# A change to a kernel

A Trainium2 kernel in raw Bass. Each change is traced through the code before it is run; then its result is given, and at the end why.

## The inputs

From the reference program:

~~~python
kernel_name = 'mk_adj_preln_d2_adj_r2_72ab54'
_drawn_inputs = setup_inputs
def setup_inputs(seed: int=0):
    np.random.seed(seed)
    _w = jnp.asarray
    def _rec_inputs():
        import jax
        import jax.numpy as jnp
        _gk = jax.random.key(seed)
        x = -0.0002928 + 1 * jax.random.normal(jax.random.fold_in(_gk, 1), (4096, 256), jnp.float32)
        _a = jax.random.bernoulli(jax.random.fold_in(_gk, 2), 0.00195312, (4096, 4096))
        adj = _a.astype(jnp.int32)
        return (x, adj)
    x, adj = _rec_inputs()
    def _L0_gnn_setup():
        import jax, jax.numpy as jnp
        import numpy as np
        N, D_IN, D_OUT = (4096, 256, 256)
        key = jax.random.key(seed)
        ks = jax.random.split(key, 8)
        scale_in = 1.0 / np.sqrt(D_IN)
        scale_cat = 1.0 / np.sqrt(2 * D_OUT)
        return {'x': jax.random.normal(ks[0], (N, D_IN), dtype=jnp.float32), 'adj': jax.random.randint(ks[1], (N, N), 0, 2, dtype=jnp.int32), 'W_self': jax.random.uniform(ks[2], (D_IN, D_OUT), jnp.float32, -scale_in, scale_in), 'b_self': jax.random.uniform(ks[3], (D_OUT,), jnp.float32, -scale_in, scale_in), 'W_nb': jax.random.uniform(ks[4], (D_IN, D_OUT), jnp.float32, -scale_in, scale_in), 'b_nb': jax.random.uniform(ks[5], (D_OUT,), jnp.float32, -scale_in, scale_in), 'W_comb': jax.random.uniform(ks[6], (2 * D_OUT, D_OUT), jnp.float32, -scale_cat, scale_cat), 'b_comb': jax.random.uniform(ks[7], (D_OUT,), jnp.float32, -scale_cat, scale_cat)}
    _L0_gnn_all = _L0_gnn_setup()
    _L0_gnn_in = {k: v for k, v in _L0_gnn_all.items() if k in ('W_self', 'b_self', 'W_nb', 'b_nb', 'W_comb', 'b_comb')}
    del _L0_gnn_all
    def _L1_gnn_setup():
        import jax, jax.numpy as jnp
        import numpy as np
        NEG_SLOPE = 0.2
        N, IN_DIM, OUT_DIM, N_HEADS = (2048, 256, 256, 4)
        D_K = OUT_DIM // N_HEADS
        key = jax.random.key(seed)
        k1, k2, k3, k4, k5 = jax.random.split(key, 5)
        H = jax.random.normal(k1, (N, IN_DIM), dtype=jnp.float32)
        A = jax.random.randint(k2, (N, N), 0, 2, dtype=jnp.int32)
        W = jax.random.normal(k3, (IN_DIM, OUT_DIM), dtype=jnp.float32) * (1.0 / np.sqrt(IN_DIM))
        a_l = jax.random.normal(k4, (N_HEADS, D_K), dtype=jnp.float32) * 0.1
        a_r = jax.random.normal(k5, (N_HEADS, D_K), dtype=jnp.float32) * 0.1
        return {'H': H, 'A': A, 'W': W, 'a_l': a_l, 'a_r': a_r}
    _L1_gnn_all = _L1_gnn_setup()
    _L1_gnn_in = {k: v for k, v in _L1_gnn_all.items() if k in ('W', 'a_l', 'a_r')}
    del _L1_gnn_all
    return {'x': x, 'adj': adj, 'L0_gnn_W_self': _L0_gnn_in['W_self'], 'L0_gnn_b_self': _L0_gnn_in['b_self'], 'L0_gnn_W_nb': _L0_gnn_in['W_nb'], 'L0_gnn_b_nb': _L0_gnn_in['b_nb'], 'L0_gnn_W_comb': _L0_gnn_in['W_comb'], 'L0_gnn_b_comb': _L0_gnn_in['b_comb'], 'L1_gnn_W': _L1_gnn_in['W'], 'L1_gnn_a_l': _L1_gnn_in['a_l'], 'L1_gnn_a_r': _L1_gnn_in['a_r']}
def setup_inputs(seed=0):
    import zlib
    import numpy as np
    out = dict(_drawn_inputs(seed))
    spreads = {}
    factors = {'L0_gnn_b_self': 5.646, 'L0_gnn_b_nb': 5.091, 'L0_gnn_b_comb': 3.1, 'L1_gnn_a_l': 3.606}
    for name, (base, spread) in spreads.items():
        noise = np.random.default_rng([zlib.crc32(name.encode()), seed]).standard_normal(out[name].shape)
        drawn = base * np.exp(spread * noise) if base else spread * noise
        out[name] = jnp.asarray(drawn.astype(out[name].dtype))
    for name, factor in factors.items():
        out[name] = (out[name] * factor).astype(out[name].dtype)
    return out
~~~

## The kernel

This version passes the check below. Parts that the changes do not touch are left out, as marked.

~~~python
from contextlib import ExitStack
import concourse.bass as bass
from concourse import mybir
F32 = mybir.dt.float32
F16 = mybir.dt.float16
BF16 = mybir.dt.bfloat16
F8 = mybir.dt.float8e4
I32 = mybir.dt.int32
I8 = mybir.dt.int8
U8 = mybir.dt.uint8
U16 = mybir.dt.uint16
ALU = mybir.AluOpType
ACT = mybir.ActivationFunctionType
AX_X = mybir.AxisListType.X
P = 128
N = 4096
D = 256
H = 4
DK = D // H
NK = N // (2 * P)
NT = 2 * NK
ONE = 0xB8
# ... lines 23 to 25 left out
GSCALE = 16.0
# ... lines 27 to 29 left out
DV = DK + 1
STRIP = 1024
NS = N // STRIP
NJ = STRIP // P
# ... lines 34 to 40 stand in the diff
PR = 4
def build(nc, x, adj, W_self, b_self, W_nb, b_nb, W_comb, b_comb, W, a_l, a_r, out):
    own_d = nc.dram_tensor("own_scratch", (NK, P, 2 * D), F32, kind="Internal").ap()
    x1_d = nc.dram_tensor("x1_scratch", (NT, P, D), F32, kind="Internal").ap()
    wh_d = nc.dram_tensor("wh_scratch", (NT, P, D), F32, kind="Internal").ap()
    s_d = nc.dram_tensor("s_scratch", (NG, STRIP), F32, kind="Internal").ap()
# ... lines 47 to 57 stand in the diff
    with ExitStack() as ctx:
        def sb(name, shape, dt):
            return ctx.enter_context(nc.sbuf_tensor(name, shape, dt))
        def psum(name, shape, dt):
            return ctx.enter_context(nc.psum_tensor(name, shape, dt))
        def sem(name):
            return ctx.enter_context(nc.semaphore(name))
        def early(k, at, n):
            return mask[:, k, N // 2 + 2 * at:N // 2 + 2 * (at + n)].bitcast(F32)
        mask = sb("mask", [P, NK, N], U16)
        mask32 = mask[:, :, :].bitcast(I32)
        sr = sb("sr", [P, NT, 3 * H], F32)
# ... lines 70 to 77 stand in the diff
        wc = early(2, 0, 4 * D).rearrange("p (c d) -> p c d", c=4)
# ... lines 79 to 84 left out
        diagf = early(5, 2 * D, 2 * P).rearrange("p (e n) -> p e n", e=2)
        bcol = early(5, 2 * D + 2 * P, 4)
        xin = early(6, 0, 4 * D).rearrange("p (b d) -> p b d", b=2)
# ... lines 88 to 95 left out
        shift = early(13, 64, 2)
# ... lines 97 to 108 stand in the diff
        h1T = late[:, 4 * D:6 * D].bitcast(F16).rearrange("p (e h d) -> p e h d", e=2, h=2)
        wh = late[:, 6 * D:8 * D].rearrange("p (e d) -> p e d", e=2)
        wext = late[:, 8 * D:8 * D + 2 * E1].bitcast(F16).rearrange("p (h c n) -> p h c n", h=2, c=2)
        stats1 = sb("stats1", [P, 6], F32)
        mv1 = sb("mv1", [P, 2], F32)
        std1 = sb("std1", [P, 1], F32)
        rstd1 = sb("rstd1", [P, 1], F32)
# ... lines 116 to 120 left out
        at = NT * 2 * VBLK
# ... lines 122 to 126 left out
        spare = g_flat[:, at:NT * 2 * D].bitcast(F32)
        def by_head(i):
# ... lines 129 to 138 stand in the diff
        total = late[:, 0:NJ * VBLK].rearrange("p (j n) -> p j n", j=NJ)
# ... lines 140 to 153 stand in the diff
        waits_passed = sem("waits_passed")
# ... lines 155 to 159 left out
        consts = sem("consts")
# ... lines 161 to 167 left out
        x_in = [sem(f"x_in{i}") for i in range(2)]
# ... lines 169 to 177 left out
        high_ready = sem("high_ready")
# ... lines 179 to 191 stand in the diff
        x1m_ready = sem("x1m_ready")
# ... lines 193 to 205 left out
        late_out = sem("late_out")
# ... lines 207 to 212 left out
        sT_ready = sem("sT_ready")
        s_row_ready = sem("s_row_ready")
        s_out = sem("s_out")
# ... lines 216 to 240 left out
        y_ready = sem("y_ready")
        stored = sem("stored")
        def wait_pair(eng, gr, q):
# ... lines 244 to 247 left out
            if q < NQ - 1:
# ... lines 249 to 262 stand in the diff
                                 ).then_inc(bias_in, 16)
            sp.dma_start(bcomb, b_comb.rearrange("(a d) -> a d", a=1).partition_broadcast(P)
                         .rearrange("p a d -> p (a d)")).then_inc(bias_in, 16)
            sp.dma_start(w_raw[:, :, 0:D], W.rearrange("(c p) d -> p c d", p=P)).then_inc(watt_in, 16)
# ... lines 267 to 296 stand in the diff
            for e in range(2):
                sp.wait_ge(wh_out[e], 16 * CH)
# ... lines 299 to 305 stand in the diff
            def load_s(gr):
                sp.dma_start(srow[gr % 2], s_d[gr:gr + 1, :].partition_broadcast(P)
                             .rearrange("p o n -> p (o n)")).then_inc(s_in[gr % 2], 16)
            def load_x1(gr):
                if gr:
                    sp.wait_ge(y_ready, gr)
                sp.dma_start(x1s[:, :, :], x1_v[gr % NS, gr // NS]).then_inc(x1_in, 16)
            def load_wh(h):
                sp.wait_ge(tmp_ready, 2 * PIECES.index((h, 0, 2 * CH)))
# ... lines 315 to 335 stand in the diff
            sp.wait_ge(wh_mm_ready, NT)
# ... lines 337 to 348 left out
            sp.wait_ge(stored, STORES * (NG + 1))
        @block.gpsimd
# ... lines 351 to 356 stand in the diff
            nc.gpsimd.affine_select(out=ident[:, :], in_=ident[:, :], compare_op=ALU.not_equal, fill=1.0,
                                    base=0, pattern=[[-1, P]], channel_multiplier=1).then_inc(consts, 1)
            for e in range(2):
                nc.gpsimd.affine_select(out=diagf[:, e, :], in_=diagf[:, e, :], compare_op=ALU.not_equal,
# ... lines 361 to 368 stand in the diff
                    pool.dma_start(own_d[bass.ds(i * 2 + b, 1)].rearrange("o p d -> p (o d)"),
# ... lines 370 to 387 stand in the diff
                               ).then_inc(x1_out[e], 16)
            def store_wh(t, e):
                pool.wait_ge(wh_ready, t + 1)
                pool.dma_start(wh_d[bass.ds(t, 1)].rearrange("o p d -> p (o d)"), wh[:, e, :]
# ... lines 392 to 415 stand in the diff
            store_wh(NT - 2, 0)
            pool.wait_ge(agg_ready, NT)
            nc.gpsimd.memset(whx[:, :, DK:DV], VSCALE).then_inc(ones_set, 1)
        @block.tensor
        def _(pe):
# ... lines 421 to 453 left out
            def products(k, b, e):
# ... lines 455 to 463 left out
                last.then_inc(mm_ready, 1)
# ... lines 465 to 467 left out
            with pe.Fori(0, NP2 - 1) as i:
                for b in range(2):
                    products(i * 2 + (b + 1), 1 - b, 0)
                    transposes(i * 2 + (b + 2), b)
# ... lines 472 to 502 stand in the diff
                if not isinstance(t, int) or t >= 1:
                    pe.wait_ge(h1T_copied, t)
                for c in range(2):
                    last = nc.tensor.transpose(ps_h[:, c * P:(c + 1) * P], h1[:, e, c * P:(c + 1) * P], ident[:, :])
                last.then_inc(h1T_ready, 1)
            def wh_product(t, e):
                pe.wait_ge(h1T_copied, t + 1)
                if not isinstance(t, int) or t >= 1:
                    pe.wait_ge(sr_ready, t)
                for c in range(2):
                    for hp, wp in ((0, 0), (0, 1), (1, 0)):
                        last = nc.tensor.matmul(ps_w[:, 0:E1], h1T[:, e, hp, c * P:(c + 1) * P],
# ... lines 515 to 539 stand in the diff
            nc.tensor.transpose(ps_r[0:H, 0:P], rmax[:, 1, :], ident[:, :]).then_inc(rT_ready, 1)
            pe.wait_ge(rtop_step, 2)
# ... lines 542 to 557 stand in the diff
                return last
            z32 = sgn.bitcast(I32)
            with pe.Fori(0, NG) as gr:
                for q in range(NQ):
                    pe.wait_ge(val_ready, gr // NS * NQ + (q + 1))
                    pe.wait_ge(z_ready, gr * NQ + (q + 1))
                    hold(pe, waits_passed)
                    for j in range(NJ):
                        if q == 0:
                            pe.wait_ge(plus_ready, gr * NJ + (j + 1))
                            hold(pe, waits_passed)
                        branch(q, j, 1, z32, ZR)
                    pe.wait_ge(pos_ready, gr * NQ + (q + 1))
                    hold(pe, waits_passed)
                    for j in range(NJ):
                        last = branch(q, j, 0, pos, PR)
                        if q == NQ - 1:
                            last.then_inc(pe_bank, 1)
                    if q < NQ - 1:
# ... lines 577 to 582 stand in the diff
                nc.scalar.activation(std, mv[:, :, 1], ACT.Sqrt, bias=eps[:, 0:1]).then_inc(std_ready, 1)
            def norm(k, b):
# ... lines 585 to 587 left out
                for e in range(2):
                    last = nc.scalar.activation(h[:, b, e * D:(e + 1) * D], xin[:, b, e * D:(e + 1) * D], ACT.Relu,
                                                bias=shift[:, e:e + 1], scale=rstd[:, e:e + 1])
                last.then_inc(h_ready, 1)
            def high_hT(k, b):
                act.wait_ge(hT_ready, k + 1)
                nc.scalar.activation(hT[0][:, b, :], ps_hT[b][:, :], ACT.Copy).then_inc(hT_high, 1)
# ... lines 595 to 601 stand in the diff
# ... lines 602 to 613 left out
            nc.scalar.activation(wext[:, 0, :, :], w_raw, ACT.Copy, scale=WSCALE).then_inc(ab_high, 1)
            with act.Fori(0, NP2 - 1) as i:
                for b in range(2):
# ... lines 617 to 619 left out
# ... lines 620 to 633 stand in the diff
                act.wait_ge(norm1_ready, t + 1)
                if not isinstance(t, int) or t >= 2:
# ... lines 636 to 638 left out
                nc.scalar.activation(x1[:, e, :], x1[:, e, :], ACT.Copy, bias=-1.0).then_inc(x1m_ready, 1)
            def high_h1T(t, e):
                act.wait_ge(h1T_ready, t + 1)
                nc.scalar.activation(h1T[:, e, 0, :], ps_h[:, 0:D], ACT.Copy).then_inc(h1T_high, 1)
            def copy_wh(t, e, k):
                act.wait_ge(wh_mm_ready, t + 1)
                if not isinstance(k, int) or k:
                    act.wait_ge(wh_out[e], k * 16)
# ... lines 647 to 667 stand in the diff
            with act.Fori(2, NK - 1) as k:
# ... lines 669 to 686 left out
            def read_minus(gr):
                for j in range(NJ):
                    act.wait_ge(pe_bank, gr * NJ + (j + 1))
# ... lines 690 to 695 left out
                    nc.scalar.activation(total[:, j, :], acc[j][:, VBLK:2 * VBLK], ACT.Copy,
# ... lines 697 to 702 stand in the diff
                nc.scalar.activation(ey[:, i * NJ // 2:(i + 1) * NJ // 2, :], y[:, i * NJ // 2:(i + 1) * NJ // 2, :],
# ... lines 704 to 717 left out
# ... lines 718 to 724 stand in the diff
# ... lines 725 to 731 left out
            for gr in range(1, NG):
                for q in range(NQ):
# ... lines 734 to 745 left out
                    if q == (7 if gr % NS == 0 else 5):
                        exps(gr - 1)
# ... lines 748 to 759 stand in the diff
                dve.wait_ge(dve_step, k * 2 + 1)
                if not isinstance(k, int) or k:
                    dve.wait_ge(h_ready, k)
                hold(dve, waits_passed)
                for e in range(2):
                    last = nc.vector.bn_aggr(mv[:, e, :], stats[:, e, :])
                last.then_inc(var_ready, 1)
# ... lines 767 to 776 left out
            def outputs(k, b, i):
                if not isinstance(i, int) or i:
                    dve.wait_ge(own_out[b], i * 16)
                for e in range(2):
                    bank = ps_mm[2 * b + e]
# ... lines 782 to 790 stand in the diff
# ... lines 791 to 793 left out
            nc.vector.tensor_copy(bwide, bcol.unsqueeze(2).to_broadcast([P, 4, P])).then_inc(bwide_ready, 1)
# ... lines 795 to 820 left out
            nc.vector.scalar_tensor_tensor(wext[:, 1, :, :], w_raw, WSCALE, wext[:, 0, :, :],
                                           ALU.mult, ALU.subtract).then_inc(ab_ready, 1)
            dve.wait_ge(ab_ready, 4)
            def two_pairs(i):
                for b in range(2):
                    variances(i * 2 + (b + 2), b, i + 1)
                    low_hT(i * 2 + (b + 1), 1 - b)
# ... lines 828 to 879 stand in the diff
                dve.wait_ge(h1T_high, t + 1)
# ... lines 881 to 911 stand in the diff
                if gr == NG:
# ... lines 913 to 931 left out
            def pos_of(gr, q):
# ... lines 933 to 940 stand in the diff
# ... lines 941 to 973 left out
            def sums(gr):
                dve.wait_ge(plus_ready, (gr + 2) * NJ)
                nc.vector.tensor_tensor(total[:, :, 0:DV], total[:, :, 0:DV], total[:, :, DV:VBLK], ALU.add
                                        ).then_inc(num_ready, 1)
            def denominators(gr):
                dve.wait_ge(num_ready, gr + 1)
                nc.vector.tensor_scalar(den[:, 0, :], total[:, :, DK], 1e-30, None, ALU.max).then_inc(den_step, 1)
                dve.wait_ge(den_step, gr * 2 + 1)
                nc.vector.reciprocal(den[:, 1, :], den[:, 0, :]).then_inc(den_step, 1)
            def divide(gr):
                dve.wait_ge(den_step, gr * 2 + 2)
                if gr:
                    dve.wait_ge(stored, gr * 32)
                else:
                    dve.wait_ge(x1_in, 16)
                nc.vector.tensor_tensor(y[:, :, :], total[:, :, 0:DK],
                                        den[:, 1, :].unsqueeze(2).to_broadcast([P, NJ, DK]), ALU.mult
# ... lines 991 to 996 left out
            def finish(gr):
                dve.wait_ge(add_step, gr + 1)
# ... lines 999 to 1012 stand in the diff
            nc.vector.tensor_reduce(rmax[:, 0, :], sr[:, 0:NT - 1, H:2 * H].rearrange("p t h -> p h t"), AX_X, ALU.max
# ... lines 1014 to 1129 left out
def hold(eng, waits_passed):
    eng.sem_inc(waits_passed, 1)
def dve_has(k, b):
    return b == 1 and k % 2 == 1
ASIGN = sum(not dve_has(k, b) for k in range(NK) for b in range(2))
# ... lines 1135 to 1140 stand in the diff
        "L0_gnn_b_comb", "L1_gnn_W", "L1_gnn_a_l", "L1_gnn_a_r"]
# ... lines 1142 to 1156 left out
~~~

## The check

Each version is built for the chip and then run in the instruction-level simulator with its race detector on. The run must end, and the outputs must be finite and agree with the reference within bounds. A version can fail by a data race, a semaphore race, a deadlock, NaN or inf, wrong values, a read of memory that it has not written, or a refusal by the build. The simulator fills memory that was never written with NaN and refuses most reads of bytes that still belong to an earlier tile. The race detector takes semaphore waits and drains, with what follows from them, as order. Queue order serves between TensorE's matmuls and transposes, except in the row-tile case below; on another engine it does not order a compute instruction's write after an earlier compute instruction's read, whatever the distance. It also counts as data races, when nothing orders them, two engines on one PSUM bank and 32-partition quadrant, reads included; two matmuls from different row tiles of one tiling mode into one bank and quadrant; and two Pool instructions in which different Q7 cores both read or both write the same 16 partitions, the cores being counted from each operand's start partition. A wait on an engine's compute instruction covers its earlier compute instructions. Most reads of SBUF or PSUM bytes last written under another tensor's name are refused, padding included.

## Change 1, to the kernel above

~~~diff
--- before.py
+++ after.py
@@ -34,7 +34,11 @@
 NG = H * NS
 VBLK = 2 * DV
 CH = 4
-STORES = 32
+UN = 4
+UP = P // UN
+STORES = 32 * UN
+GD = 2 * D + 2
+TURN = 11
 NCH = NK // CH
 NQ = NK // 2
 ZR = 8
@@ -47,11 +51,10 @@
     s0_d = nc.dram_tensor("s0_scratch", (1, STRIP), F32, kind="Internal").ap()
     x1_v = x1_d.rearrange("(s j) p (h d) -> s h p j d", j=NJ, h=H)
     wh_v = wh_d.rearrange("t p (h d) -> h p t d", h=H)
-    out_v = out.rearrange("(s k p e) (h d) -> s h e p k d", s=NS, p=P, e=2, h=H)
-    x_v = x.rearrange("(k p e) d -> k p (e d)", p=P, e=2)
-    adj_v = adj.rearrange("(k p e) m -> k p (e m)", p=P, e=2)
+    out_v = out.rearrange("(a s k i e) (h d) -> s h a e i k d", a=UN, s=NS, i=UP, e=2, h=H)
+    x_v = x.rearrange("(a k i e) d -> a k i (e d)", a=UN, i=UP, e=2)
+    adj_v = adj.rearrange("(f k j e) (a c) -> k f a j e c", f=UN, j=UP, e=2, a=UN)
     HALF = N // 2
-    HK = NK // 2
     NP2 = NK // 2
     E1 = D + 3 * H
     WS = STRIP // 2
@@ -70,8 +73,7 @@
         diag = sb("diag", [P, 2 * P], U16)
         ident = sb("ident", [P, P], F32)
         ones = sb("ones", [P, 1], F32)
-        g = sb("g", [P, NT, 2 * D], F16)
-        identb = sb("identb", [P, P], BF16)
+        g = sb("g", [P, NT, GD], F16)
         eps = sb("eps", [P, 1], F32)
         w_in = [early(i, 0, 2 * D).rearrange("p (c d) -> p c d", c=2) for i in (0, 1)]
         wT = [early(i, 2 * D, 2 * D).rearrange("p (q d) -> p q d", q=2) for i in (0, 1)]
@@ -97,12 +99,12 @@
         stage = sb("stage", [P, 2, HALF], I32)
         bits = sb("bits", [P, 2, HALF], U8)
         junk = sb("junk", [P, HALF], U8)
-        degp = sb("degp", [P, NT, 2], F32)
-        mT = sb("mT", [P, 2, N // 2], BF16)
+        stage2 = sb("stage2", [P, HALF], I32)
+        halves = [stage[:, 0, :], stage[:, 1, :], stage2[:, :]]
         rows = sb("rows", [P, 4, D], F32)
         own = rows[:, 0:2, :]
         xt = rows[:, 2:4, :]
-        deg = sb("deg", [P, 3], F32)
+        deg = sb("deg", [P, 2], F32)
         late = sb("late", [P, 4 * 2 * D + 2 * E1], F32)
         x1 = late[:, 0:2 * D].rearrange("p (e d) -> p e d", e=2)
         h1 = late[:, 2 * D:4 * D].rearrange("p (e d) -> p e d", e=2)
@@ -129,10 +131,9 @@
             return spare[:, i * H * NT:(i + 1) * H * NT].rearrange("p (h t) -> p h t", h=H)
         dr, y_c, bound = (by_head(i) for i in range(3))
         ex = spare[:, 3 * H * NT:5 * H * NT].rearrange("p (i h t) -> p i h t", i=2, h=H)
-        s_row = spare[:, 5 * H * NT:6 * H * NT]
-        s_c = by_head(6)
+        s_c = by_head(5)
         sgn = stage[:, :, :].rearrange("p f m -> p (f m)").bitcast(I8).rearrange("p (k n) -> p k n", k=ZR)
-        pos = mT[:, :, :].rearrange("p e m -> p (e m)").bitcast(I32).rearrange("p (k n) -> p k n", k=PR)
+        pos = stage2[:, :].rearrange("p (k n) -> p k n", k=PR)
         fac = junk[:, :].bitcast(F32).rearrange("p (i h t) -> p i h t", i=4, h=H)
         srow = [bits[:, :, :].rearrange("p f m -> p (f m)").bitcast(F32),
                 rows[:, :, :].rearrange("p e d -> p (e d)")]
@@ -140,14 +141,14 @@
         x1s = late[:, NJ * VBLK:NJ * (VBLK + DK)].rearrange("p (j n) -> p j n", j=NJ)
         y = late[:, NJ * (VBLK + DK):NJ * (VBLK + 2 * DK)].rearrange("p (j n) -> p j n", j=NJ)
         ey = late[:, NJ * (VBLK + 2 * DK):NJ * (VBLK + 3 * DK)].rearrange("p (j n) -> p j n", j=NJ)
+        s_row = late[0:H * NK, NJ * (VBLK + 2 * DK):NJ * (VBLK + 2 * DK) + 2 * P]
         ps_t32 = [psum(f"ps_t{i}", [P, 2 * D], F32)[:, :] for i in range(2)]
         ps_a = [psum(f"ps_a{i}", [P, 2 * D], F32) for i in range(2)]
         ps_x = [psum(f"ps_x{i}", [P, 2 * D], F32) for i in range(2)]
         ps_h = psum("ps_h", [P, 2 * D], F32)
         ps_w = psum("ps_w", [P, 2 * D], F32)
-        ps_t = [t.bitcast(BF16) for t in ps_t32]
         acc = ps_x + ps_t32 + ps_a + [ps_h, ps_w]
-        ps_s = ps_x[0][:, 0:P]
+        ps_s = ps_x[0][0:H * NK, 0:2 * P]
         ps_r = ps_x[1]
         ps_mm = ps_x + ps_a
         ps_hT = [ps_h, ps_w]
@@ -179,13 +180,10 @@
         own_ready = sem("own_ready")
         mm_free = sem("mm_free")
         own_out = [sem(f"own_out{i}") for i in range(2)]
-        stage_in = [sem(f"stage_in{i}") for i in range(2)]
+        stage_in = [sem(f"stage_in{i}") for i in range(3)]
         row_in = [sem(f"row_in{i}") for i in range(2)]
         bits_ready = sem("bits_ready")
-        deg_ready = sem("deg_ready")
-        words_ready = sem("words_ready")
-        words_copied = sem("words_copied")
-        kept = sem("kept")
+        turned = sem("turned")
         agg_ready = sem("agg_ready")
         post_step = sem("post_step")
         x1_ready = sem("x1_ready")
@@ -249,14 +247,17 @@
                 eng.wait_ge(pe_pair, gr * (NQ - 1) + q + 1)
             else:
                 eng.wait_ge(pe_bank, (gr + 1) * NJ)
+        def last_rows(eng, i, a):
+            for e in range(2):
+                eng.dma_start(out_v[NS - 1, H - 1, a, e, :, i * 2:i * 2 + 2],
+                              y[a * UP:(a + 1) * UP, i * NJ // 2:(i + 1) * NJ // 2, :]
+                              .rearrange("p (k e) d -> p e k d", e=2)[:, e]).then_inc(stored, 16)
         block = ctx.enter_context(nc.Block())
         @block.sync
         def _(sp):
-            sp.dma_start(xin[:, 0, :], x_v[0]).then_inc(x_in[0], 16)
             for i, w in enumerate((W_self, W_nb)):
                 sp.dma_start(w_in[i], w.rearrange("(c p) d -> p c d", p=P)).then_inc(wpair_in, 16)
             sp.dma_start(wc, W_comb.rearrange("(c p) d -> p c d", p=P)).then_inc(wc_in, 16)
-            sp.dma_start(xin[:, 1, :], x_v[1]).then_inc(x_in[1], 16)
             with nc.allow_non_contiguous_dma(reason="bias vectors as columns, 256 elements each"):
                 for i, b in enumerate((b_self, b_nb)):
                     sp.dma_start(bcol[:, 2 * i:2 * i + 2], b.rearrange("(c p) -> p c", p=P)
@@ -267,30 +268,30 @@
             for i, a in enumerate((a_l, a_r)):
                 sp.dma_start(abc[:, i, :], a.rearrange("(o h) d -> o (h d)", o=1).partition_broadcast(P)
                              .rearrange("p a d -> p (a d)")).then_inc(watt_in, 16)
-            def adj_rows(k, e):
-                for f in range(2):
-                    if not (isinstance(k, int) and k == 0 and e == 0):
-                        sp.wait_ge(bits_ready, (k * 2 + e) * 2 - 1 + f)
-                    sp.dma_start(stage[:, f, :],
-                                 adj_v[bass.ds(k, 1), :, e * N + f * HALF:e * N + (f + 1) * HALF]
-                                 .rearrange("o p m -> p (o m)")).then_inc(stage_in[f], 16)
-            adj_rows(0, 0)
+            def adj_rows(n):
+                if n >= 3:
+                    sp.wait_ge(bits_ready, n - 2)
+                for a in range(UN):
+                    sp.dma_start(halves[n % 3][a * UP:(a + 1) * UP, :].rearrange("p (e c) -> p e c", e=2),
+                                 adj_v[n // UN, n % UN, a]).then_inc(stage_in[n % 3], 16)
+            for n in range(3):
+                adj_rows(n)
             with sp.Fori(0, NP2 - 1) as i:
                 for b in range(2):
                     sp.wait_ge(h_ready, i * 2 + b + 1)
-                    sp.dma_start(xin[:, b, :], x_v[bass.ds(i * 2 + (b + 2), 1)].rearrange("o p d -> p (o d)")
-                                 ).then_inc(x_in[b], 16)
-            adj_rows(0, 1)
-            with sp.Fori(1, NK) as k:
-                for e in range(2):
-                    adj_rows(k, e)
+                    for a in range(UN):
+                        sp.dma_start(xin[a * UP:(a + 1) * UP, b, :],
+                                     x_v[a, bass.ds(i * 2 + (b + 2), 1)].rearrange("o i d -> (o i) d")
+                                     ).then_inc(x_in[b], 16)
+            for n in range(3, 2 * NT):
+                adj_rows(n)
             sp.wait_ge(sr_ready, NJ)
             with nc.allow_non_contiguous_dma("s is turned from a column into a row"):
-                sp.dma_start(s0_d.rearrange("o (j p) -> p (o j)", p=P),
-                             sr[:, 0:NJ, 0:1].rearrange("p j o -> p (j o)")).then_inc(late_out, 16)
-            sp.wait_ge(late_out, 16)
-            sp.wait_ge(words_ready, NT * 2)
-            sp.wait_ge(deg_ready, NT * 2)
+                for e in range(2):
+                    sp.dma_start(s0_d.rearrange("o (j p e) -> e p (o j)", p=P, e=2)[e],
+                                 sr[:, 0:NJ, 0:1].rearrange("p (j e) o -> p e (j o)", e=2)[:, e]).then_inc(late_out, 16)
+            sp.wait_ge(late_out, 32)
+            sp.wait_ge(turned, NT * 2)
             sp.dma_start(srow[0], s0_d[0:1, :].partition_broadcast(P).rearrange("p o n -> p (o n)")
                          ).then_inc(s_in[0], 16)
             sp.wait_ge(agg_ready, NT)
@@ -299,7 +300,7 @@
             sp.dma_start(whx[:, 0:2 * CH, 0:DK], wh_v[0, :, 0:2 * CH, :]).then_inc(wh_first[0], 16)
             sp.wait_ge(wh_ready, NT)
             sp.dma_start(wh_d[NT - 1], wh[:, 1, :]).then_inc(late_out, 16)
-            sp.wait_ge(late_out, 32)
+            sp.wait_ge(late_out, 48)
             for e in range(2):
                 sp.wait_ge(wh_out[e], 16 * (NK - e))
             sp.dma_start(whx[:, 2 * CH:NT, 0:DK], wh_v[0, :, 2 * CH:NT, :]).then_inc(wh_first[1], 16)
@@ -315,21 +316,21 @@
                 sp.dma_start(whx[:, :, 0:DK], wh_v[h]).then_inc(wh_in, 16)
             def store(gr):
                 sp.wait_ge(y_ready, gr + 1)
-                for e in range(2):
-                    sp.dma_start(out_v[gr % NS, gr // NS, e],
-                                 y[:, :, :].rearrange("p (k e) d -> p e k d", e=2)[:, e]).then_inc(stored, 16)
+                for a in range(UN):
+                    for e in range(2):
+                        sp.dma_start(out_v[gr % NS, gr // NS, a, e],
+                                     y[a * UP:(a + 1) * UP, :, :].rearrange("p (k e) d -> p e k d", e=2)[:, e]
+                                     ).then_inc(stored, 16)
             def store_half(i):
                 sp.wait_ge(y_ready, NG + i)
-                for e in range(2):
-                    sp.dma_start(out_v[NS - 1, H - 1, e, :, i * 2:i * 2 + 2],
-                                 y[:, i * NJ // 2:(i + 1) * NJ // 2, :].rearrange("p (k e) d -> p e k d", e=2)[:, e]
-                                 ).then_inc(stored, 16)
+                for a in range(UN // 2):
+                    last_rows(sp, i, a)
             def next_s(gr):
                 sp.wait_ge(act_signs, gr * ASIGN)
                 sp.wait_ge(dve_signs, gr * DSIGN)
                 load_s(gr + 1)
             sp.wait_ge(s_row_ready, 1)
-            sp.dma_start(s_d.rearrange("g (j p) -> (g j) p", p=P), s_row).then_inc(s_out, 16)
+            sp.dma_start(s_d.rearrange("g (j n) -> (g j) n", n=2 * P), s_row).then_inc(s_out, 16)
             sp.wait_ge(s_out, 16)
             sp.wait_ge(x1_ready, NT)
             load_s(1)
@@ -351,6 +352,7 @@
         def _(pool):
             nc.gpsimd.memset(ident[:, :], 0.0).then_inc(zeroed, 1)
             nc.gpsimd.memset(diagf, 0.0).then_inc(zeroed, 1)
+            nc.gpsimd.memset(g[:, :, 2 * D:2 * D + 1], 1.0)
             nc.gpsimd.memset(ones[:, :], 1.0)
             nc.gpsimd.memset(eps[:, :], EPS).then_inc(consts, 1)
             pool.wait_ge(zeroed, 2)
@@ -361,8 +363,7 @@
                                         fill=float(ONE << (8 * e)), base=0, pattern=[[-1, P]],
                                         channel_multiplier=1).then_inc(consts, 1)
             pool.wait_ge(consts, 4)
-            nc.gpsimd.tensor_copy(identb[:, :], ident[:, :]).then_inc(consts, 1)
-            nc.gpsimd.tensor_copy(diag[:, :], diagf.rearrange("p e n -> p (e n)")).then_inc(consts, 1)
+            nc.gpsimd.tensor_copy(diag[:, :].rearrange("p (n e) -> p e n", e=2), diagf).then_inc(consts, 1)
             with pool.Fori(0, NP2) as i:
                 for b in range(2):
                     pool.wait_ge(own_ready, (i * 2 + b) * 2 + 2)
@@ -370,18 +371,13 @@
                                    ownA[:, b, :]).then_inc(own_out[b], 16)
             for b in range(2):
                 pool.wait_ge(own_out[b], 16 * NP2)
-            def keep(k, e):
-                for f in range(2):
-                    pool.wait_ge(words_copied, (k * 2 + e) * 2 + (f + 1))
-                    hold(pool, waits_passed)
-                    nc.gpsimd.tensor_copy(
-                        mask32[:, f * HK:(f + 1) * HK, bass.ds((k * 2 + e) * (P // 2), P // 2)],
-                        mT[:, e, f * HK * P:(f + 1) * HK * P].bitcast(I32).rearrange("p (k n) -> p k n", k=HK)
-                    ).then_inc(kept, 1)
             def row(k, e):
-                for dst, src in ((xt, x_v), (own, own_d)):
-                    pool.dma_start(dst[:, e, :], src[bass.ds(k, 1), :, e * D:(e + 1) * D]
-                                   .rearrange("o p d -> p (o d)")).then_inc(row_in[e], 16)
+                for a in range(UN):
+                    pool.dma_start(xt[a * UP:(a + 1) * UP, e, :],
+                                   x_v[a, bass.ds(k, 1), :, e * D:(e + 1) * D].rearrange("o i d -> (o i) d")
+                                   ).then_inc(row_in[e], 16)
+                pool.dma_start(own[:, e, :], own_d[bass.ds(k, 1), :, e * D:(e + 1) * D]
+                               .rearrange("o p d -> p (o d)")).then_inc(row_in[e], 16)
             def store_x1(k, e):
                 pool.wait_ge(x1m_ready, k * 2 + (e + 1))
                 pool.dma_start(x1_d[bass.ds(k * 2 + e, 1)].rearrange("o p d -> p (o d)"), x1[:, e, :]
@@ -392,24 +388,18 @@
                                ).then_inc(wh_out[e], 16)
             row(0, 0)
             row(0, 1)
-            keep(0, 0)
-            keep(0, 1)
             store_x1(0, 0)
             row(1, 0)
             with pool.Fori(1, NK - 1) as k:
-                keep(k, 0)
                 store_x1(k - 1, 1)
                 row(k, 1)
                 store_wh(k * 2 - 2, 0)
-                keep(k, 1)
                 store_x1(k, 0)
                 row(k + 1, 0)
                 store_wh(k * 2 - 1, 1)
-            keep(NK - 1, 0)
             store_x1(NK - 2, 1)
             row(NK - 1, 1)
             store_wh(NT - 4, 0)
-            keep(NK - 1, 1)
             store_x1(NK - 1, 0)
             store_wh(NT - 3, 1)
             store_x1(NK - 1, 1)
@@ -472,31 +462,22 @@
                     products(i * 2 + (b + 1), 1 - b, 1)
             products(NK - 1, 1, 0)
             products(NK - 1, 1, 1)
-            def words(t, e):
-                for f in range(2):
-                    pe.wait_ge(bits_ready, t * 2 + (f + 1))
-                    if not isinstance(t, int) or t >= 1:
-                        pe.wait_ge(words_copied, t * 2 + (f - 1))
-                    w = bits[:, f, :].bitcast(BF16)
-                    for q in range(HK):
-                        last = nc.tensor.transpose(ps_t[f][:, q * P:(q + 1) * P], w[:, q * P:(q + 1) * P],
-                                                   identb[:, :])
-                    last.then_inc(words_ready, 1)
-            def sums(t, e, f):
-                if f == 0:
-                    pe.wait_ge(words_copied, t * 2 + 2)
-                    if not isinstance(t, int) or t >= 2:
+            def sums(t, e, first, end):
+                if first == 0:
+                    pe.wait_ge(turned, (t // 2 + 1) * UN)
+                    if t >= 2:
                         pe.wait_ge(x1_ready, t - 1)
                     hold(pe, waits_passed)
-                m = mT[:, e, :].bitcast(F8).rearrange("p (k n b) -> p k b n", k=NK, b=2)
-                for kk in range(f * HK, (f + 1) * HK):
+                for kk in range(first, end):
+                    if t == 0:
+                        pe.wait_ge(mm_free, 2 * kk + 6)
                     for b in range(2):
-                        for part in range(2):
-                            last = nc.tensor.matmul(ps_a[e][:, 0:D], m[:, kk, b, :],
-                                                    g[:, 2 * kk + b, part * D:(part + 1) * D],
-                                                    start=(kk == 0 and b + part == 0),
-                                                    stop=(kk == NK - 1 and b + part == 2))
-                if f == 1:
+                        at = bytes_of(mask32[:, kk, t // 2 * P:(t // 2 + 1) * P], e, b)
+                        nc.tensor.matmul(ps_t32[e][:, 0:D + 1], at, g[:, 2 * kk + b, D:2 * D + 1],
+                                         start=kk + b == 0, stop=kk == NK - 1 and b == 1, skip_group_check=True)
+                        last = nc.tensor.matmul(ps_t32[e][:, 0:D], at, g[:, 2 * kk + b, 0:D], start=False,
+                                                stop=kk == NK - 1 and b == 1, skip_group_check=True)
+                if end == NK:
                     last.then_inc(agg_ready, 1)
             def turn_h1(t, e):
                 pe.wait_ge(h1_ready, t + 1)
@@ -515,25 +496,13 @@
                                                 wext[:, wp, c, :], start=(c == 0 and hp + wp == 0),
                                                 stop=(c == 1 and hp == 1))
                 last.then_inc(wh_mm_ready, 1)
-            def tile(t, e, first=False, final=False):
-                sums(t, e, 0)
-                if not final:
-                    words(t + 1, 1 - e)
-                if not first:
-                    turn_h1(t - 1, 1 - e)
-                sums(t, e, 1)
-                if not first:
-                    wh_product(t - 1, 1 - e)
-            pe.wait_ge(consts, 6)
-            words(0, 0)
-            pe.wait_ge(mm_free, 2 * NK + 4)
-            tile(0, 0, first=True)
-            tile(1, 1)
-            with pe.Fori(1, NK - 1) as k:
-                for e in range(2):
-                    tile(k * 2 + e, e)
-            tile(NT - 2, 0)
-            tile(NT - 1, 1, final=True)
+            for t in range(NT):
+                sums(t, t % 2, 0, TURN)
+                if t:
+                    turn_h1(t - 1, 1 - t % 2)
+                sums(t, t % 2, TURN, NK)
+                if t:
+                    wh_product(t - 1, 1 - t % 2)
             turn_h1(NT - 1, 1)
             wh_product(NT - 1, 1)
             pe.wait_ge(rmax_ready, 1)
@@ -542,16 +511,17 @@
             nc.tensor.matmul(ps_r[:, P:P + H], ones[0:H, 0:1].to_broadcast([H, P]), rtop[:, 1:1 + H],
                              start=True, stop=True).then_inc(rall_ready, 1)
             pe.wait_ge(s_compact, 1)
-            nc.tensor.transpose(ps_s, s_c.rearrange("p h t -> p (h t)"), ident[:, :]).then_inc(sT_ready, 1)
+            for e in range(2):
+                last = nc.tensor.transpose(ps_s[:, e * P:(e + 1) * P],
+                                           s_c.rearrange("p h (k e) -> p e (h k)", e=2)[:, e, :], ident[:, :])
+            last.then_inc(sT_ready, 1)
             pe.wait_ge(s_row_ready, 1)
-            def bytes_of(t):
-                return t.bitcast(F8).rearrange("p (n b) -> p b n", b=2)
             def branch(q, j, br, ring, size):
                 for k in (2 * q, 2 * q + 1):
                     for b in range(2):
                         last = nc.tensor.matmul(
                             acc[j][:, br * VBLK:(br + 1) * VBLK],
-                            bytes_of(ring[:, k % size, j * (P // 2):(j + 1) * (P // 2)])[:, b, :],
+                            bytes_of(ring[:, k % size, j // 2 * P:(j // 2 + 1) * P], j % 2, b),
                             val[:, 2 * k + b, br * VBLK:(br + 1) * VBLK],
                             start=br == 1 and k == 0 and b == 0, stop=k == NK - 1 and b == 1,
                             skip_group_check=True)
@@ -577,6 +547,9 @@
                         last.then_inc(pe_pair, 1)
         @block.scalar
         def _(act):
+            for b in range(2):
+                for a in range(UN):
+                    act.dma_start(xin[a * UP:(a + 1) * UP, b, :], x_v[a, b]).then_inc(x_in[b], 16)
             act.wait_ge(consts, 4)
             def stds(k):
                 act.wait_ge(var_ready, k + 1)
@@ -595,7 +568,7 @@
             def highs(k, b):
                 for e in range(2):
                     act.wait_ge(mm_ready, k * 2 + (e + 1))
-                    nc.scalar.activation(g[:, bass.ds(k * 2 + e, 1), 0:D], ps_mm[2 * b + e][:, D:2 * D].unsqueeze(1),
+                    nc.scalar.activation(g[:, bass.ds(k * 2 + e, 1), D:2 * D], ps_mm[2 * b + e][:, D:2 * D].unsqueeze(1),
                                          ACT.Copy, scale=GSCALE / WSCALE).then_inc(high_ready, 1)
             stds(0)
             norm(0, 0)
@@ -620,14 +593,6 @@
                     high_hT(i * 2 + (b + 2), b)
             highs(NK - 2, 0)
             highs(NK - 1, 1)
-            def degrees(t):
-                for f in range(2):
-                    if not isinstance(t, int) or t or f:
-                        act.wait_ge(deg_ready, t * 2 + f)
-                    act.wait_ge(bits_ready, t * 2 + (f + 1))
-                    nc.scalar.activation(junk[:, :], bits[:, f, :], ACT.Copy,
-                                         accum_out=degp[:, bass.ds(t, 1), f:f + 1].rearrange("p o f -> p (o f)")
-                                         ).then_inc(deg_ready, 1)
             def norm1(t, e):
                 act.wait_ge(var1_ready, t + 1)
                 nc.scalar.activation(std1[:, :], mv1[:, 1:2], ACT.Sqrt, bias=eps[:, 0:1]).then_inc(std1_ready, 1)
@@ -647,21 +612,15 @@
                 nc.scalar.activation(wh[:, e, :], ps_w[:, 0:D], ACT.Copy, scale=VSCALE / WSCALE).then_inc(wh_ready, 1)
                 nc.scalar.activation(sr[:, bass.ds(t, 1), :], ps_w[:, D:E1].unsqueeze(1), ACT.Copy,
                                      scale=1.0 / WSCALE).then_inc(sr_ready, 1)
-            degrees(0)
-            degrees(1)
-            degrees(2)
             norm1(0, 0)
             high_h1T(0, 0)
-            degrees(3)
             copy_wh(0, 0, 0)
             norm1(1, 1)
             def two_tiles(k):
                 high_h1T(k * 2 - 1, 1)
-                degrees(k * 2 + 2)
                 copy_wh(k * 2 - 1, 1, k - 1)
                 norm1(k * 2, 0)
                 high_h1T(k * 2, 0)
-                degrees(k * 2 + 3)
                 copy_wh(k * 2, 0, k)
                 norm1(k * 2 + 1, 1)
             two_tiles(1)
@@ -697,6 +656,8 @@
                                          scale=fac_col(fac, 3, gr, j)).then_inc(minus_ready, 1)
             def exps(gr):
                 act.wait_ge(div_ready, gr + 1)
+                if gr == 0:
+                    act.wait_ge(s_out, 16)
                 nc.scalar.activation(ey[:, :, :], y[:, :, :], ACT.Exp).then_inc(exp_ready, 1)
             def last_exps(i):
                 act.wait_ge(div_ready, NG + i)
@@ -718,7 +679,8 @@
             nc.scalar.activation(fac[:, 1, :, :], dr, ACT.Exp, scale=SLOPE).then_inc(fac_ready, 1)
             value_highs(0)
             act.wait_ge(sT_ready, 1)
-            nc.scalar.activation(s_row, ps_s, ACT.Copy).then_inc(s_row_ready, 1)
+            nc.scalar.activation(s_row.rearrange("q (n e) -> q e n", e=2), ps_s.rearrange("q (e n) -> q e n", e=2), ACT.Copy
+                                 ).then_inc(s_row_ready, 1)
             value_highs(1)
             signs(0, 2)
             act.wait_ge(expo_ready, 1)
@@ -748,12 +710,16 @@
             read_minus(NG - 1)
             last_exps(0)
             last_exps(1)
+            for i in range(2):
+                act.wait_ge(y_ready, NG + i)
+                for a in range(UN // 2, UN):
+                    last_rows(act, i, a)
         @block.vector
         def _(dve):
             dve.sem_inc(hT_copied, 2)
             dve.sem_inc(mm_free, 4)
             def variances(k, b, i):
-                dve.wait_ge(x_in[b], (i + 1) * 16)
+                dve.wait_ge(x_in[b], (i + 1) * 16 * UN)
                 for e in range(2):
                     last = nc.vector.bn_stats(stats[:, e, :], xin[:, b, e * D:(e + 1) * D])
                 last.then_inc(dve_step, 1)
@@ -782,9 +748,9 @@
                     dve.wait_ge(high_ready, k * 2 + (e + 1))
                     nc.vector.scalar_tensor_tensor(ownA[:, b, e * D:(e + 1) * D], bank[:, 0:D], 1.0 / WSCALE,
                                                    cbias, ALU.mult, ALU.add).then_inc(own_ready, 1)
-                    nc.vector.scalar_tensor_tensor(g[:, bass.ds(k * 2 + e, 1), D:2 * D].rearrange("p o d -> p (o d)"),
+                    nc.vector.scalar_tensor_tensor(g[:, bass.ds(k * 2 + e, 1), 0:D].rearrange("p o d -> p (o d)"),
                                                    bank[:, D:2 * D], GSCALE / WSCALE,
-                                                   g[:, bass.ds(k * 2 + e, 1), 0:D].rearrange("p o d -> p (o d)"),
+                                                   g[:, bass.ds(k * 2 + e, 1), D:2 * D].rearrange("p o d -> p (o d)"),
                                                    ALU.mult, ALU.subtract).then_inc(mm_free, 1)
             variances(0, 0, 0)
             factors(0)
@@ -828,52 +794,46 @@
                     factors(i * 2 + (b + 2))
                     outputs(i * 2 + b, b, i)
             two_pairs(0)
-            with dve.Fori(1, NP2 - 1) as i:
+            with dve.Fori(1, NP2 - 2) as i:
                 two_pairs(i)
-            def to_bits(t):
-                for f in range(2):
-                    dve.wait_ge(stage_in[f], (t + 1) * 16)
-                    if not (isinstance(t, int) and t == 0):
-                        dve.wait_ge(words_ready, t * 2 + (f - 1))
-                        dve.wait_ge(deg_ready, t * 2 + (f - 1))
-                    nc.vector.tensor_scalar(bits[:, f, :], stage[:, f, :], 0.0, float(ONE), ALU.is_gt, ALU.mult
-                                            ).then_inc(bits_ready, 1)
-            def copy_words(t, e):
-                for f in range(2):
-                    dve.wait_ge(words_ready, t * 2 + (f + 1))
-                    if not isinstance(t, int) or t >= 2:
-                        if f == 0:
-                            dve.wait_ge(agg_ready, t - 1)
-                        dve.wait_ge(kept, t * 2 + (f - 3))
-                    nc.vector.tensor_copy(mT[:, e, f * HK * P:(f + 1) * HK * P], ps_t[f][:, :]
-                                          ).then_inc(words_copied, 1)
-            def post(t, e, k):
-                STEPS = 6
+            def to_bits(n):
+                dve.wait_ge(stage_in[n % 3], (n // 3 + 1) * 16 * UN)
+                if n >= 2:
+                    dve.wait_ge(turned, n - 1)
+                nc.vector.tensor_scalar(bits[:, n % 2, :].rearrange("p (m e s) -> p e m s", e=2, s=2),
+                                        halves[n % 3].rearrange("p (e m s) -> p e m s", e=2, s=2),
+                                        0.0, float(ONE), ALU.is_gt, ALU.mult).then_inc(bits_ready, 1)
+            def turn(n):
+                dve.wait_ge(bits_ready, n + 1)
+                nc.vector.transpose(mask32[:, :, n * UP:(n + 1) * UP],
+                                    bits[:, n % 2, :].bitcast(I32).rearrange("p (k i) -> p k i", k=NK)).then_inc(turned, 1)
+            def post(t, between):
+                STEPS = 5
+                e, k = t % 2, t // 2
                 def link(ins, n):
                     ins.then_inc(post_step, 1)
                     dve.wait_ge(post_step, t * STEPS + n)
-                dve.wait_ge(deg_ready, t * 2 + 2)
-                link(nc.vector.tensor_reduce(deg[:, 0:1], degp[:, bass.ds(t, 1), :], AX_X, ALU.add), 1)
-                link(nc.vector.tensor_scalar(deg[:, 1:2], deg[:, 0:1], float(ONE), -GSCALE / ONE, ALU.max, ALU.mult), 2)
-                link(nc.vector.reciprocal(deg[:, 2:3], deg[:, 1:2]), 3)
                 dve.wait_ge(agg_ready, t + 1)
-                dve.wait_ge(row_in[e], (k + 1) * 32)
-                if not isinstance(t, int) or t >= 2:
+                link(nc.vector.tensor_scalar(deg[:, 0:1], ps_t32[e][:, D:D + 1], -1.0, GSCALE, ALU.min, ALU.mult), 1)
+                link(nc.vector.reciprocal(deg[:, 1:2], deg[:, 0:1]), 2)
+                dve.wait_ge(row_in[e], (k + 1) * 16 * (UN + 1))
+                if t >= 2:
                     dve.wait_ge(x1_out[e], k * 16)
                     dve.wait_ge(h1_ready, t - 1)
                     hold(dve, waits_passed)
-                link(nc.vector.scalar_tensor_tensor(x1[:, e, :], ps_a[e][:, 0:D], deg[:, 2:3], own[:, e, :],
-                                                    ALU.mult, ALU.add), 4)
+                link(nc.vector.scalar_tensor_tensor(x1[:, e, :], ps_t32[e][:, 0:D], deg[:, 1:2], own[:, e, :],
+                                                    ALU.mult, ALU.add), 3)
                 nc.vector.scalar_tensor_tensor(x1[:, e, :], x1[:, e, :], 0.0, xt[:, e, :], ALU.max, ALU.add
                                                ).then_inc(x1_ready, 1)
                 dve.wait_ge(x1_ready, t + 1)
-                link(nc.vector.bn_stats(stats1[:, :], x1[:, e, :]), 5)
-                if not isinstance(t, int) or t >= 1:
+                link(nc.vector.bn_stats(stats1[:, :], x1[:, e, :]), 4)
+                if t >= 1:
                     dve.wait_ge(h1_ready, t)
                 hold(dve, waits_passed)
                 nc.vector.bn_aggr(mv1[:, :], stats1[:, :]).then_inc(var1_ready, 1)
+                between()
                 dve.wait_ge(std1_ready, t + 1)
-                link(nc.vector.reciprocal(rstd1[:, :], std1[:, :]), 6)
+                link(nc.vector.reciprocal(rstd1[:, :], std1[:, :]), 5)
                 nc.vector.scalar_tensor_tensor(shift1[:, :], mv1[:, 0:1], -1.0, rstd1[:, :], ALU.mult, ALU.mult
                                                ).then_inc(norm1_ready, 1)
             def low_h1T(t, e):
@@ -881,31 +841,34 @@
                 nc.vector.tensor_tensor(h1T[:, e, 1, :], ps_h[:, 0:D], h1T[:, e, 0, :], ALU.subtract
                                         ).then_inc(h1T_copied, 1)
             def set_self_edges(k):
-                dve.wait_ge(kept, k * 4 + 4)
-                hold(dve, waits_passed)
-                blk = mask32[:, bass.ds(k, 1), bass.ds(k * P, P)].rearrange("p o n -> p (o n)")
+                dve.wait_ge(consts, 5)
+                dve.wait_ge(agg_ready, 2 * k + 2)
+                blk = mask32[:, k, k * P:(k + 1) * P]
                 nc.vector.tensor_tensor(blk, blk, diag[:, :].bitcast(I32), ALU.bitwise_or).then_inc(self_edges, 1)
+            to_bits(0)
+            turn(0)
+            two_pairs(NP2 - 2)
             low_hT(NK - 1, 1)
-            to_bits(0)
+            for n in range(1, UN):
+                to_bits(n)
+                turn(n)
             outputs(NK - 2, 0, NP2 - 1)
             outputs(NK - 1, 1, NP2 - 1)
-            copy_words(0, 0)
-            to_bits(1)
-            copy_words(1, 1)
-            to_bits(2)
-            post(0, 0, 0)
-            copy_words(2, 0)
-            low_h1T(0, 0)
-            to_bits(3)
-            post(1, 1, 0)
-            with dve.Fori(1, NK - 1) as k:
-                for e in range(2):
-                    copy_words(k * 2 + (e + 1), 1 - e)
-                    low_h1T(k * 2 + (e - 1), 1 - e)
-                    to_bits(k * 2 + (e + 2))
-                    if e == 0:
-                        set_self_edges(k - 1)
-                    post(k * 2 + e, e, k)
+            for n in range(UN, UN + 2):
+                to_bits(n)
+                turn(n)
+            for t in range(NT - 2):
+                n = 2 * t + UN + 2
+                more = n < 2 * NT
+                post(t, lambda: to_bits(n) if more else None)
+                if more:
+                    turn(n)
+                    to_bits(n + 1)
+                low_h1T(t, t % 2)
+                if more:
+                    turn(n + 1)
+                if t % 2 == 0 and t:
+                    set_self_edges(t // 2 - 1)
             def signs(gr, q):
                 if q == NQ:
                     gr, q = gr + 1, 0
@@ -933,8 +896,7 @@
                 dve.wait_ge(z_ready, gr * NQ + q + 1)
                 wait_pair(dve, gr, q - PR // 2)
                 if gr == 0 and q < 2:
-                    dve.wait_ge(agg_ready, NT - 1 + q)
-                    dve.wait_ge(kept, 2 * (NT - 1 + q))
+                    dve.wait_ge(bits_ready, 2 * NT)
                 nc.vector.tensor_scalar(pos[:, 2 * q % PR:2 * q % PR + 2, :],
                                         sgn[:, 2 * q % ZR:2 * q % ZR + 2, :].bitcast(I32), 1, TWO_BITS,
                                         ALU.logical_shift_right, ALU.bitwise_and).then_inc(pos_ready, 1)
@@ -999,14 +961,11 @@
                 nc.vector.scalar_tensor_tensor(y[:, :, :], y[:, :, :], 0.0, ey[:, :, :], ALU.max, ALU.add
                                                ).then_inc(y_ready, 1)
             dve.sem_inc(plus_ready, NJ)
-            copy_words(NT - 1, 1)
-            low_h1T(NT - 3, 1)
-            set_self_edges(NK - 2)
-            post(NT - 2, 0, NK - 1)
+            post(NT - 2, lambda: set_self_edges(NK - 2))
             low_h1T(NT - 2, 0)
             signs(0, 0)
             signs(0, 1)
-            post(NT - 1, 1, NK - 1)
+            post(NT - 1, lambda: None)
             z_of(0, 0)
             low_h1T(NT - 1, 1)
             dve.wait_ge(sr_ready, NT - 1)
@@ -1135,6 +1094,8 @@
 DSIGN = NT - ASIGN
 def sign_bytes(sgn, k, b):
     return sgn[:, k % ZR, :].rearrange("p (n b) -> p b n", b=2)[:, b, :]
+def bytes_of(words, e, b):
+    return words.bitcast(F8).rearrange("p (n e b) -> p e b n", e=2, b=2)[:, e, b, :]
 def fac_col(fac, i, gr, j):
     return fac[:, i, :, :].rearrange("p h t -> p (h t)")[:, gr * NJ + j:gr * NJ + j + 1]
 _INS = ["x", "adj", "L0_gnn_W_self", "L0_gnn_b_self", "L0_gnn_W_nb", "L0_gnn_b_nb", "L0_gnn_W_comb",
~~~

### Trace

1. Inventory in diff order.
 - Constants: UN=4, UP=32, STORES 32 -> 128, GD=514, TURN=11.
 - Views: `out_v`, `x_v`, `adj_v` split rows by `a` (4 groups of 1024).
 - `g` widens to GD. `identb`, `degp`, `mT` go. `stage2`, `halves` arrive. `deg` is 2 wide.
 - `s_c` moves to by_head(5), `pos` to `stage2`, `s_row` into `late`. `ps_s` becomes [64, 256] in `ps_x[0]`.
 - `stage_in` has 3 entries. `turned` replaces `deg_ready`, `words_ready`, `words_copied`, `kept`.
 - SP: adjacency, x, s0 and y transfers become several DMAs each. `last_rows` is shared with ACT.
 - Pool: memset of the ones column, `diag` interleaved, `keep` removed, `row` makes 5 DMAs.
 - PE: `words` removed, `sums` accumulates in `ps_t32`, `bytes_of` takes e and b, s is transposed in two parts.
 - ACT: x loads, high part at D:2D, `degrees` removed, a wait on `s_out`.
 - DVE: `to_bits`, `turn`, `post`, self edges, new schedule, `pos_of` wait.

2. Layout. Partition 32a+j of `halves` holds row f*1024+k*64+2j+e, columns a*1024+c. `to_bits` puts bytes (e,s) in word m, so the source column is 2m+s. `bits[:, n % 2, :]` is 2048 bytes = 512 words = 16 blocks of 32. A 32x32 transpose sends m=32k+i to partition 32a+i and word n*32+j. `x_v` puts row a*1024+k*64+2i+e on the same partition 32a+i, chunk k. The contraction index matches. With n=4k'+f, tile words f*32+j match the output order (a,k,i,e). n=63 ends at 2048, which is in bounds. The Trainium skill gives the DVE transpose as 32x32 blocks into SBUF; it does not say how int32 elements are carried.

3. Staging. `adj_rows(n)` makes four DMAs, and DVE waits `(n // 3 + 1) * 16 * UN`. At n=0 that is 64 and at n=63 it is 22*64, for 22 uses of slot 0. Reissue waits `bits_ready >= n-2`, so bits n-3 are done and no later group is in flight on the slot: every wait needs all increments issued. `bits` slot reuse waits `turned >= n-1`, which is turn n-2. Closed.

4. Do turns overwrite early data? `early` begins at u16 column 2048, word 1024, reached first at n=32, issued in the t=13 trip. `post(13)` has by then waited `agg_ready`, and PE's t=0 tile waited every `mm_free` up to 2*15+6=36=4+32. The weight and x phase is over.

5. Progress of PE and DVE. PE tile t needs `turned >= (t//2+1)*4`. Before `post(t)` DVE has made 2t+6 turns; t=0 gives 6 against 4, t=28 gives 62 against 60, and t=29 makes n=64, so no more. `outputs` run after turn 3 and wait on nothing from tile 0. No cycle.

6. PSUM sums. The first matmul covers 257 columns with start at kk=b=0; the second accumulates 256 columns with start=False. One bank, 1028 bytes. The group has one clearing matmul. Byte 0xB8 acts as -1, so column D is minus the degree; `min(-1)` times GSCALE has the right sign and the quotient is positive. `g` high is at D:2D and low at 0:D in both writer and reader. The ones column comes from Pool's memset, ahead of the `consts` increments, and the phase-one results chain from those through ACT's `wait_ge(consts, 4)`. Closed.

7. Self edges. `consts` reaches 5: eps, ident, two diagf, diag. DVE waits 5 and `agg_ready >= 2k+2`, so PE has finished with that block. `diag` is interleaved (n e) as the mask words are. Closed.

8. s row. `ps_s` is 64 rows by 256. `s_row` starts at 8*(130+128)=2064, ends at 2320, and `late` has 2048+536=2584. It overlays `wext`, whose last reader `wh_product(NT-1)` precedes `sr_ready`, from which s is formed. `exps(0)` overwrites it only after `s_out >= 16`. The interleave matches `s0_d`'s (j p e). Closed.

9. `pos` in `stage2`: n=62 is its last use; DVE waits `bits_ready >= 64`. `srow[0]` over `bits` waits `turned >= 64`. Closed.

10. Does every user of `stored` follow the new count? `store(gr)` now runs `for a in range(UN)` and `for e in range(2)`, each `.then_inc(stored, 16)`: eight DMAs, 128 per group. The final wait is 128*17=2176. Increments: 15 groups give 1920, and the two halves give 2*4*2*16=256, total 2176. That wait closes.

11. The remaining printed user is in `divide`, which the diff leaves alone: `dve.wait_ge(stored, gr * 32)`. The next instruction writes `y[:, :, :]`. Before, group 0 issued two DMAs and 32 meant both. Now at gr=1 eight DMAs reading y can be in flight and the wait is for 32, which any two complete DMAs meet. At gr=2 it is 64, already reachable within group 0's 128. At gr=14 it is 448, while 14*128=1792 is needed.

12. Could queue order settle which two meet the wait? All eight are on SP. The Trainium skill's DMA page says completion is not FIFO per issuing engine, and that increments of in-flight DMAs sharing a semaphore can fill a count for one another. So the wait at 32 has no determined set of increments, and the other six reads of y are not ordered before DVE's write either.

13. Could another wait cover the store? `load_x1` waits `y_ready` and `next_s` waits sign counts; neither waits on `stored`. `den_step` and `num_ready` come from the accumulator reads. Lines 337 to 348 of SP are left out.

14. The other split DMAs were multiplied properly: `x_in` by 16*UN, `row_in` by 16*(UN+1), `late_out` to 32 and then 48 with the third DMA issued after 32. `stored` in `divide` alone was missed.

15. Weighing. The forecast is failure at `divide(1)`. Two faults share one line: a wait that different DMA increments can meet, and DVE overwriting y under unfinished stores. The ambiguous wait comes first, since it belongs to the instruction before y is written; the data race follows. Wrong values would need slow stores. The semaphore race ranks first and the data race is the near alternative.

Verdict before the run: it fails with a semaphore race (chance of passing: 5 in 100).

### Result

The version failed with a semaphore race.

~~~text
SemaphoreRace: DVE (I-7034) waits for semaphore $194 stored >= 32, which can be met by SP (I-464) (incremented it to 16), SP (I-465) (incremented it to 32) and also by SP (I-470) (incremented it to 112), SP (I-471) (incremented it to 128): on hardware the wait may pass after either.
~~~

## Trying a fix

Step 11 found it: DVE I-7034 is the wait `dve.wait_ge(stored, gr * 32)` of `divide(1)`. SP I-464 and I-465 bring `stored` to 32, yet SP I-470 and I-471 of the same group run on to 128. The wait must count `STORES` per group.

~~~diff
--- before.py
+++ after.py
@@ -946,5 +946,5 @@
                 dve.wait_ge(den_step, gr * 2 + 2)
                 if gr:
-                    dve.wait_ge(stored, gr * 32)
+                    dve.wait_ge(stored, gr * STORES)
                 else:
                     dve.wait_ge(x1_in, 16)
~~~

At `divide(gr)` exactly gr groups of eight DMAs have been issued, since the next group waits for a later `y_ready`; `gr * STORES` therefore needs every increment. The last divide needs at most 15 * 128 = 1920, which groups 0 to 14 supply, so no deadlock arises. The final 2176 stays reachable. The remaining risk is a fault hidden by this one, or an old count in a left-out line. Chance of passing: 85 in 100.

The patched version passed the check.

The run confirms that `gr * STORES` removes the race and that none of the checked faults remains; the patched version was not run on a chip. It cures the fault with no needless order and gives up no part of the change. One phrase of the forecast is false: "exactly gr groups of eight DMAs have been issued". DVE may reach the wait before SP issues them all, so it is at most gr groups.

## Why change 1 failed

The deciding rule comes from the message and from the Trainium skill's DMA page: DMAs in flight that share a semaphore can fill the count for one another. Before the change, two DMAs per group made the literal equal to every increment then due. A chip could be harmed too (not run): DVE may write `y` while six or more of the eight stores still read it, giving wrong output rows.

The trace in hindsight. The forecast was right, and by the real cause. Step 11 decided it; steps 12 and 13 removed queue order and the other printed waits as cover.

Two false statements. Step 1 says that `adj_v` splits its rows by `a`; the code splits its rows by `f` and its columns by `a`, as step 2 then reads it. Step 5 says "`outputs` run after turn 3". Only the last two calls do; those inside `two_pairs` run before `turn(0)` or between `turn(0)` and `turn(1)`. The absence of a cycle does not depend on it.

Step 13 noted left-out SP lines; the message confirms that nothing there removes the ambiguity. Step 15's second fault, the overwrite of `y`, is likely real but unreported; the patched version lacks it, since 128*gr covers all earlier stores. The passing run supports the closings in steps 3 to 9 for the simulator only.

To carry over. When a change splits one transfer into several DMAs on a shared semaphore, recompute every wait on that semaphore, including literals in unchanged lines of other engines. Each must count every increment of the DMAs whose completion it needs. An increment that it leaves out must be ordered after the wait or after the increments that it counts.
